# A change to a kernel

A Trainium2 kernel in raw Bass. Each change is traced through the code before it is run; then its result is given, and at the end why.

## The inputs

From the reference program:

~~~python
kernel_name = 'mk_adj_ffn_d1_adj_r2_e1c5f3'
_drawn_inputs = setup_inputs
def setup_inputs(seed: int=0):
    np.random.seed(seed)
    _w = jnp.asarray
    def _rec_inputs():
        import jax
        import jax.numpy as jnp
        _gk = jax.random.key(seed)
        x = -0.0002928 + 1 * jax.random.normal(jax.random.fold_in(_gk, 1), (4096, 256), jnp.float32)
        _w = (1.0 + jnp.arange(4096, dtype=jnp.float32)) ** (-0.5)
        _w = _w / _w.mean()
        _pij = jnp.clip(0.000976562 * _w[:, None] * _w[None, :], 0.0, 1.0)
        _a = jax.random.uniform(jax.random.fold_in(_gk, 2), (4096, 4096)) < _pij
        _a = jnp.logical_or(_a, jnp.eye(4096, dtype=bool))
        _af = _a.astype(jnp.float32)
        _af = _af * jax.random.uniform(jax.random.fold_in(_gk, 3), (4096, 4096), jnp.float32, 0.05, 1)
        adj = _af
        return (x, adj)
    x, adj = _rec_inputs()
    def _L0_gnn_setup():
        import jax, jax.numpy as jnp
        import numpy as np
        N = 4096
        IN_C = 256
        OUT_C = 256
        key = jax.random.key(seed)
        k1, k2, k3 = jax.random.split(key, 3)
        x = jax.random.normal(k1, (N, IN_C), dtype=jnp.float32)
        adj = jax.random.uniform(k2, (N, N), dtype=jnp.float32)
        w = jax.random.uniform(k3, (IN_C, OUT_C), dtype=jnp.float32)
        return {'x': x, 'adj': adj, 'w': w}
    _L0_gnn_all = _L0_gnn_setup()
    _L0_gnn_in = {k: v for k, v in _L0_gnn_all.items() if k in ('w',)}
    del _L0_gnn_all
    def _L0_ffn_setup():
        import jax, jax.numpy as jnp
        import numpy as np
        B, S, H, E, K = (8, 2048, 256, 8, 2)
        key = jax.random.key(seed)
        ks = jax.random.split(key, 7)
        s_h = 1.0 / np.sqrt(H)
        s_2h = 1.0 / np.sqrt(2 * H)
        return {'x': jax.random.normal(ks[0], (B, S, H), dtype=jnp.float32), 'gate_w': jax.random.uniform(ks[1], (H, E), minval=-s_h, maxval=s_h, dtype=jnp.float32), 'gate_b': jax.random.uniform(ks[2], (E,), minval=-s_h, maxval=s_h, dtype=jnp.float32), 'w1': jax.random.uniform(ks[3], (E, H, 2 * H), minval=-s_h, maxval=s_h, dtype=jnp.float32), 'b1': jax.random.uniform(ks[4], (E, 2 * H), minval=-s_h, maxval=s_h, dtype=jnp.float32), 'w2': jax.random.uniform(ks[5], (E, 2 * H, H), minval=-s_2h, maxval=s_2h, dtype=jnp.float32), 'b2': jax.random.uniform(ks[6], (E, H), minval=-s_2h, maxval=s_2h, dtype=jnp.float32)}
    _L0_ffn_all = _L0_ffn_setup()
    _L0_ffn_in = {k: v for k, v in _L0_ffn_all.items() if k in ('gate_w', 'gate_b', 'w1', 'b1', 'w2', 'b2')}
    del _L0_ffn_all
    return {'x': x, 'adj': adj, 'L0_gnn_w': _L0_gnn_in['w'], 'L0_ffn_gate_w': _L0_ffn_in['gate_w'], 'L0_ffn_gate_b': _L0_ffn_in['gate_b'], 'L0_ffn_w1': _L0_ffn_in['w1'], 'L0_ffn_b1': _L0_ffn_in['b1'], 'L0_ffn_w2': _L0_ffn_in['w2'], 'L0_ffn_b2': _L0_ffn_in['b2']}
def setup_inputs(seed=0):
    import zlib
    import numpy as np
    out = dict(_drawn_inputs(seed))
    spreads = {}
    factors = {'L0_ffn_gate_b': 3.717, 'L0_ffn_b1': 8.0, 'L0_ffn_b2': 7.128}
    for name, (base, spread) in spreads.items():
        noise = np.random.default_rng([zlib.crc32(name.encode()), seed]).standard_normal(out[name].shape)
        drawn = base * np.exp(spread * noise) if base else spread * noise
        out[name] = jnp.asarray(drawn.astype(out[name].dtype))
    for name, factor in factors.items():
        out[name] = (out[name] * factor).astype(out[name].dtype)
    return out
~~~

## The kernel

This version passes the check below. Parts that the changes do not touch are left out, as marked.

~~~python
from contextlib import ExitStack
import concourse.bass as bass
from concourse import mybir
F32 = mybir.dt.float32
F32R = mybir.dt.float32r
BF16 = mybir.dt.bfloat16
I32 = mybir.dt.int32
U32 = mybir.dt.uint32
ALU = mybir.AluOpType
ACT = mybir.ActivationFunctionType
AX = mybir.AxisListType
P = 128
N = 4096
C = 256
KC = C // P
NT = N // P
BW = 512
SUB = BW // P
NB = N // BW
RING = 5
SPARE = 4
YT = 2
SLOT = SUB * BW
GUESS = float(0x5F3759DF)
NATURAL = [1, 2, 3, 4, 4, 4, 4, 4]
ORDER = [(0, 0), (1, 0), (2, 0), (3, 0), (1, 1), (2, 1), (3, 1), (0, 1), (2, 2), (3, 2), (0, 2), (1, 2),
# ... lines 27 to 31 left out
CUTS = [[{0}, {1, 2, 3}, {4, 5, 6, 7}], [{0, 1}, {2, 3}, {4, 5, 6, 7}], [{0, 1, 2}, {3, 4, 5, 6, 7}],
        [{0, 1, 2, 3}, {4, 5, 6, 7}], [{0, 1, 2, 3, 4}, {5, 6, 7}], [{0, 1, 2, 3, 4, 5}, {6, 7}],
        [{0, 1, 2, 3, 4, 5, 6}, {7}], [{0, 1, 2, 3, 4, 5, 6, 7}]]
PIECES_AT = [None, (1, 2, 2, 3, 3, 3), (4, 5, 6, 7, 7), (8, 9, 10, 11), (13, 14, 16, 18), (20, 21, 23, 24),
             (26, 28, 30, 32), (33, 34, 36, 37)]
SPARE_UNTIL = (4, 4, 6, 6)
TWO_HALVES = 42
EPS = 1e-5
E = 8
F = 512
KF = F // P
SLOTS = 2 * NT + E - 1
FAR = 3.0e38
CW = 2 * NT
NOTE = 2
PAGES = E * NT
MATRICES = [(0, 0, "both"), (0, 1, "both"), (0, 2, "both"), (0, 3, "both"), (0, 4, "both"), (0, 5, "both"),
            (0, 6, "both"), (0, 7, "both"), (1, 4, "both"), (1, 5, "both"), (1, 0, "both"), (1, 1, "both"),
            (1, 6, "both"), (1, 7, "both"), (1, 3, "both"), (1, 2, "both")]
STAGED = [0, 1, 2, 3, 4, 5, 0, 1, 2, 3, 4, 5, 0]
BETWEEN = [(41, 42, 43), (41, 43, 44), (45, 46, 47)]
RAWS = 2
TOGETHER = 8
LEAVES = (42, 45, 48, 50, 53, 56, 60)
ROUTES = [(7, 6), (5, 4), (1,), (0,), (3,), (2,)]
BY_POOL = (7, 8, 9, 10, 11)
AFTER = ((3, 4, 5, 6), (12, 13, 14, 15))
STAGES = 6
BIASES = 15
SLOT_HOTS = 7
WHOLE = float(2 ** 23)
NOTES = 3
READY = 41
WIDTHS = dict(ident=P, before=P, lane=P, tile=SLOTS, expert=E, step=NT, column=CW, row=1)
def const_slices():
    at, out = 0, {}
    for name, width in WIDTHS.items():
        out[name] = slice(at, at + width)
        at += width
    return out, at
class Chain:
    def __init__(self, eng, sem):
        self.eng, self.sem, self.n = eng, sem, 0
    def step(self, ins):
        self.n += 1
        ins.then_inc(self.sem, 1)
        self.eng.wait_ge(self.sem, self.n)
class Piece:
    def __init__(self, t, runs):
        self.t, self.runs = t, runs
        self.width = runs[0][2]
class Block:
    def __init__(self, i, j):
        self.i, self.j = i, j
        self.diagonal = i == j
        self.sums = j < NATURAL[i]
        self.first = self.closes = False
class Group:
    def __init__(self, i, blocks, whole, ends):
        self.i, self.blocks, self.whole, self.ends = i, blocks, whole, ends
class Unit:
    def __init__(self, u, tile, count):
        self.u, self.tile, self.count = u, tile, count
class Route:
    def __init__(self, u, tile, count, last):
        self.u, self.tile, self.count, self.last = u, tile, count, last
        self.at = 0
def pieces_of(t):
    at, width = NATURAL[t] * BW, N - NATURAL[t] * BW
    tiles = [t * SUB + r for r in range(SUB)]
    out = []
    while width >= SLOT // 2 + BW:
        big = min(SLOT, width)
        out += [Piece(t, [(n, at, big)]) for n in tiles]
        at, width = at + big, width - big
    if width:
        together = max(1, SLOT // width)
        out += [Piece(t, [(n, at, width) for n in tiles[k:k + together]]) for k in range(0, SUB, together)]
    return out
class Plan:
    def __init__(self):
# ... lines 113 to 127 left out
        for n, g in enumerate(self.groups):
            g.n = n
            g.blocks[0].first, g.blocks[-1].closes = True, True
        for g in sorted(groups, key=lambda g: g.blocks[0].n):
            halves = range(2 if g.blocks[-1].n >= TWO_HALVES else 3)
# ... lines 133 to 141 left out
        self.units = [Unit(u, g.i * SUB, SUB) for u, g in enumerate(self.ending[:-1])]
# ... lines 143 to 151 left out
    def scripted(self):
        end = self.mult[-1].n
        steps = range(-1, end + 1)
        evicts, inside, after = ({n: [] for n in steps} for _ in range(3))
        late = []
        for g in self.groups:
            if g is not self.ending[-1]:
                (evicts[g.blocks[-1].n + 2] if g.blocks[-1].n + 2 <= end else late).append(("evict", g))
        loads = {n: [] for n in steps}
        for b in self.mult:
# ... lines 162 to 171 left out
        for t in range(1, NB):
            for p, n in zip(self.pieces[t], PIECES_AT[t], strict=True):
                pieces[n].append(p)
        columns = {}
# ... lines 176 to 196 left out
        for n, steps_of in enumerate(BETWEEN):
            for kind, at in zip(("fetch", "high", "low"), steps_of, strict=True):
                (notes_at if kind == "fetch" else inside)[at].append((kind, n))
        first = list(self.pieces[0])
# ... lines 201 to 232 left out
    def numbered(self):
# ... lines 234 to 272 left out
        self.runs_by = [sum(len(p.runs) for ps_ in self.pieces[:t + 1] for p in ps_) for t in range(NB)]
        late = sorted(range(RING), key=lambda s: -free_at[holders[s]])
        place = {old: new for new, old in enumerate(late)}
        for kind, what in self.script:
            if kind in ("piece", "load") and what.slot < RING:
                what.slot = place[what.slot]
        self.holders = [holders[k] for k in late] + holders[RING:]
def graph_layer(nc, ctx, x, adj, adj_rows, w, gate_w, gate_b, b1, b2, const, rows, notes, sums, consts, at_const, acc,
                ids, dst, gates, tile_expert, due, raw, weights, spare, b1a, b2a):
    plan = Plan()
    units, routes, ending = plan.units, plan.routes, plan.ending
    end = plan.mult[-1]
    def sb(name, shape, dt=F32, ctx=ctx):
        return ctx.enter_context(nc.sbuf_tensor(name, shape, dt))
    def ps(name, shape):
        return ctx.enter_context(nc.psum_tensor(name, shape, F32))
    def sem(name):
        return ctx.enter_context(nc.semaphore(name))
    flat = "p t c -> p (t c)"
    w1r, w1l, w2r = weights.w1r, weights.w1l, weights.w2r
    zr = w1r.rearrange("p e k f -> p (e k f)").rearrange("p (t c) -> p t c", c=C)
# ... lines 294 to 344 left out
    w_raw, xht = sum_v[:, 1, :, 0:C], sum_v[:, 2, :, :]
    ident = consts[:, at_const["ident"]]
    def ring(k):
        return raw[:, k, :, :] if k < RING else spare[k - RING][:, :, :]
    def dinv(tile):
        return roots[:, tile // SUB, 0, tile % SUB:tile % SUB + 1]
    def both(tile):
        return roots[:, tile // SUB, 1, tile % SUB:tile % SUB + 1]
    kept = RING - (STAGES - 2) // 2
    zeros = eb[:, 0, :]
    room = xe[:, :, :, :].rearrange("p h t c -> p (h t c)")
    paged = room[:, 0:P * NOTE * PAGES // P].rearrange("p (c r) -> p c r", c=PAGES // P)
    owner = room[:, P * NOTE * PAGES // P:P * NOTE * PAGES // P + PAGES // P * SLOTS].rearrange("p (c q) -> p c q", q=SLOTS)
    room = room[:, P * NOTE * PAGES // P + PAGES // P * SLOTS:]
    hots_at = E * NT + 4 * E
    def lane_hot(n):
        if n < 8:
            return eb[:, n // 2, n % 2 * P:(n % 2 + 1) * P]
        return xh[:, n // 4 % 2, 2 + n // 2 % 2, n % 2 * P:(n % 2 + 1) * P]
    def slot_hot(n):
        at = hots_at + n % SLOT_HOTS * 2 * SLOTS
        return room[:, at:at + 2 * SLOTS].rearrange("p (d q) -> p d q", d=2)
    ps_prod = ps("ps_prod", [P, 2, SUB, C])
    ps_x = ps("ps_x", [P, 2, BW])
    ps_y = ps("ps_y", [P, 2, BW])
    halves = [ps_prod[:, 0], ps_prod[:, 1], ps_x.rearrange("p h (a c) -> p (h a) c", c=C)]
    xt_parts = [ps_x.rearrange("p h i -> p (h i)"), ps_prod[:, 1].rearrange(flat)]
    y_parts = [ps_y.rearrange("p h i -> p (h i)"), ps_prod[:, 0].rearrange(flat)]
    ps_gate = ps_y[:, 0, 0:NT * E].rearrange("p (t e) -> p t e", e=E)
    ps_deg = ps_y[:, 1, 0:NT]
    ps_rank = ps_y[:, 1, NT:NT + NT * E].rearrange("p (t e) -> p t e", e=E)
    ps_slots = ps_x[:, 0, 0:(NOTE + 2) * SLOTS].rearrange("p (k q) -> p k q", q=SLOTS)
    ps_new = ps_y[:, 1, NT + NT * E:NT + NT * E + E]
    const_loaded = sem("const_loaded")
    w_loaded = sem("w_loaded")
    gate_loaded = sem("gate_loaded")
    x_loaded = [sem(f"x_loaded{i}") for i in range(NB)]
    raw_loaded = [sem(f"raw_loaded{i}") for i in range(RING + SPARE)]
    ones_set = sem("ones_set")
    means_set = sem("means_set")
    w_mean = sem("w_mean")
    w_centred = sem("w_centred")
    w_high = sem("w_high")
    w_low = sem("w_low")
    v_step = sem("v_step")
    moments_ready = sem("moments_ready")
    xt_made = sem("xt_made")
    xt_high = sem("xt_high")
    xt_low = sem("xt_low")
    y_made = sem("y_made")
# ... lines 395 to 404 left out
    pair_done = sem("pair_done")
    acc_added = sem("acc_added")
    e_made = sem("e_made")
    relu_made = sem("relu_made")
# ... lines 409 to 420 left out
    owner_ready = sem("owner_ready")
    slots_made = sem("slots_made")
    hots_made = sem("hots_made")
    hots_used = sem("hots_used")
    x2_stored = [sem(f"x2_stored{i}") for i in range(2)]
    last_stored = [sem("last_rows_stored"), sem("last_x2_stored")]
    tables_set = sem("tables_set")
    number_set = sem("number_set")
    diff_ready = sem("diff_ready")
    exp_ready = sem("exp_ready")
    mask_ready = sem("mask_ready")
    guess_ready = sem("guess_ready")
    p_step = sem("p_step")
    rank_made = sem("rank_made")
    place_ready = sem("place_ready")
    note_ready = sem("note_ready")
    weights_loaded = [sem(f"weights_loaded{n}") for n in range(len(MATRICES))]
    weights_high = sem("weights_high")
    low_by_v = sem("low_by_v")
    low_by_p = sem("low_by_p")
    b_loaded = sem("b_loaded")
    x_strip = x.rearrange("(b t p) c -> b p t c", t=SUB, p=P)
    def of_unit(ap, unit):
        return ap[unit.tile * P:(unit.tile + unit.count) * P, :].rearrange("(t p) c -> p t c", p=P)
    def pairs_by(u):
        return sum(v.count for v in units[:u]) // YT
    def added_by(unit):
        return len(plan.groups) + unit.u - (len(units) - 2) if unit.count == YT else ending[unit.u].n + 1
    def sent_by(u):
        return 16 * 2 * sum(v.count for v in routes[u % NOTES:u:NOTES])
    def low_by(n):
        mine = [k for k in range(n + 1) if MATRICES[k][2] != "high" and (k in BY_POOL) == (n in BY_POOL)]
        return low_by_p if n in BY_POOL else low_by_v, len(mine)
    def stage_of(n):
        early = len(BETWEEN)
        if n < early:
            return sum_v[:, 0 if n >= RAWS else n], -1 if n < RAWS else n - 2 if n == RAWS else n - 1
        k = STAGED[n - early]
        where = ring_end[:, k] if k < STAGES - 2 else sum_v[:, k - STAGES + 2]
        before = [early + m for m in range(n - early) if STAGED[m] == k]
        return where, before[-1] if before else -1 if k < STAGES - 2 else early - 1
    def staged(n):
        where = stage_of(n)[0]
        return where if len(where.shape) == 2 else where.rearrange("p h i -> p (h i)")
    def let_go(eng, n):
        if MATRICES[n][2] == "high":
            eng.wait_ge(weights_high, n + 1)
        else:
            eng.wait_ge(*low_by(n))
    def fetch(eng, n):
        src = matrix(n)[0]
        eng.dma_start(staged(n).rearrange("p (k f) -> p k f", f=src.shape[1]), src.rearrange("(p k) f -> p k f", p=P)
                      ).then_inc(weights_loaded[n], 16)
    def rows_gone(eng, n):
        second, e, _ = MATRICES[n]
        for unit in units if second else ():
            if unit.tile // SUB == e:
                stored = (last_stored[1], 16 * 2) if unit in units[-2:] else (x2_stored[unit.u % 2], 16 * (unit.u // 2 + 1))
                eng.wait_ge(*stored)
                eng.wait_ge(xh_ready, unit.u + 1)
    def parts_free(e):
        return end.n if e // (E // 4) % 2 == 0 else end.n + 1
    def matrix(n):
        second, e, what = MATRICES[n]
        src = (weights.w2 if second else weights.w1)[e]
        parts_of = (weights.w2r, weights.w2l) if second else (weights.w1r, weights.w1l)
        high, low = (v[:, e].rearrange("p k f -> p (k f)") for v in parts_of)
        return src, passing[:, 1] if what == "low" else high, low
    block = ctx.enter_context(nc.Block())
    @block.sync
    def _(sp):
        def load_x(unit):
            if unit.u >= 2:
                sp.wait_ge(x2_ready, unit.u - 1)
            sp.dma_start(xe[:, unit.u % 2, 0:unit.count, :], of_unit(x, unit)).then_inc(xe_loaded[unit.u % 2], 16)
        def store(unit):
            sp.wait_ge(x2_ready, unit.u + 1)
            if unit.u >= 2:
                sp.wait_ge(x2_stored[unit.u % 2], 16 * (unit.u // 2))
            else:
                sp.wait_ge(cleared, 16 * (1 + PAGES // P))
            sp.dma_start(of_unit(sums, unit), acc[:, unit.tile:unit.tile + unit.count, :]
                         ).then_inc(x2_stored[unit.u % 2], 16)
            sp.wait_ge(xh_ready, unit.u + 1)
            sp.dma_start(of_unit(rows, unit), xh[:, unit.u % 2, 0:unit.count, :]
                         ).then_inc(rows_stored[unit.u % 2], 16)
        def free(slot_user):
            if isinstance(slot_user, Piece):
                sp.wait_ge(summed_a, slot_user.n_run)
            elif slot_user:
                sp.wait_ge(a_low, slot_user.n + 1)
                if slot_user.sums:
                    sp.wait_ge(summed_v, slot_user.n_sum)
        for kind, b in plan.script:
# ... lines 515 to 529 left out
            if kind == "z" and b == NB - 1:
                sp.dma_start(gw[:, :, :], gate_w.rearrange("(p k) e -> p k e", p=P)).then_inc(gate_loaded, 16)
                sp.dma_start(gb[:, 0, :], gate_b.partition_broadcast(P)).then_inc(gate_loaded, 16)
            if kind == "x_again":
                sp.wait_ge(z_low, NT)
# ... lines 535 to 537 left out
                if b.u + 2 < len(units):
                    load_x(units[b.u + 2])
                store(b)
            if kind == "fetch":
                if stage_of(b)[1] >= 0:
                    let_go(sp, stage_of(b)[1])
                else:
                    sp.wait_ge(deg_made, max(plan.columns_by))
                fetch(sp, b)
        for n in range(len(BETWEEN), len(MATRICES)):
            older = stage_of(n)[1]
            if older >= 0:
                let_go(sp, older)
            elif STAGED[n - len(BETWEEN)] >= STAGES - 2:
                sp.wait_ge(deg_made, max(plan.columns_by))
            elif STAGED[n - len(BETWEEN)] % 2 == 0:
                free(plan.holders[kept + STAGED[n - len(BETWEEN)] // 2])
            fetch(sp, n)
            if n == BIASES:
                for k in range(kept):
                    free(plan.holders[k])
                sp.dma_start(b1a[:, :, :], b1.rearrange("e f -> (e f)").partition_broadcast(P)).then_inc(b_loaded, 16)
                sp.dma_start(b2a[:, :, :], b2.rearrange("e f -> (e f)").partition_broadcast(P)).then_inc(b_loaded, 16)
        sp.wait_ge(b_loaded, 32)
        for q in range(2):
            sp.wait_ge(rows_stored[q], 16 * len(units[:-2][q::2]))
            sp.wait_ge(x2_stored[q], 16 * len(units[:-2][q::2]))
            sp.wait_ge(last_stored[q], 16 * 2)
    @block.gpsimd
    def _(pool):
        pool.memset(means[:, :], 1.0 / C).then_inc(means_set, 1)
        pool.memset(ones[:, :], 1.0).then_inc(ones_set, 1)
        pool.memset(ones_b[:, :], 1.0).then_inc(tables_set, 1)
        pool.wait_ge(const_loaded, 16)
        pool.tensor_copy(before_b[:, :], consts[:, at_const["before"]]).then_inc(tables_set, 1)
        lane, paged_by = consts[:, at_const["row"]], Chain(pool, p_step)
        paged_by.step(pool.tensor_scalar(page_of[:, 0:1], lane, float(NT), None, ALU.is_ge))
        for k in range(2, P // NT):
            paged_by.step(pool.tensor_scalar(page_of[:, 1:2], lane, float(NT * k), None, ALU.is_ge))
            paged_by.step(pool.tensor_tensor(page_of[:, 0:1], page_of[:, 0:1], page_of[:, 1:2], ALU.add))
        paged_by.step(pool.tensor_scalar(page_of[:, 1:2], page_of[:, 0:1], float(P // NT), None, ALU.add))
        paged_by.step(pool.tensor_scalar(page_at[:, :], page_of[:, 0:1], -float(NT), lane, ALU.mult, ALU.add))
        paged_by.step(pool.tensor_scalar(follows[:, :], page_at[:, :], 1.0, None, ALU.is_ge))
        for k in range(0, SLOTS + 1, 2):
            paged_by.step(pool.memset(before_it[:, max(k - 1, 0):min(k + 1, SLOTS)], 8.0 * k))
# ... lines 583 to 587 left out
        def send_notes(route, part):
            pool.wait_ge(place_ready, route.u + 1)
            pool.wait_ge(note_ready, route.u + 1)
            for n in range(part * SUB, (part + 1) * SUB):
                for k in range(2):
                    to = place[:, route.u % NOTES, k, n:n + 1].bitcast(U32)
                    pool.indirect_dma_start(notes, bass.IndirectOffsetOnAxis(ap=to, axis=0),
                                            note[:, route.u % NOTES, k, n, :], None).then_inc(notes_sent[route.u % NOTES], 16)
        def row_roots(unit):
            step = paged_by.step
            pool.wait_ge(guess_ready, unit.u + 1)
            a, r, tmp = (rp[:, k, 0:unit.count] for k in range(3))
            out = rstd[:, unit.u % 2, 0:unit.count]
            for n in range(3):
                step(pool.tensor_tensor(tmp, r, r, ALU.mult))
                step(pool.tensor_tensor(tmp, tmp, a, ALU.mult))
                step(pool.tensor_scalar(tmp, tmp, -0.5, 1.5, ALU.mult, ALU.add))
                step(pool.tensor_tensor(r if n < 2 else out, tmp, r, ALU.mult))
            step(pool.tensor_tensor(tmp, mv[:, unit.tile:unit.tile + unit.count, 0], out, ALU.mult))
            pool.tensor_scalar(shift[:, unit.u % 2, 0:unit.count], tmp, -1.0, None, ALU.mult).then_inc(shift_ready, 1)
        def low_part(n):
            _, high, low = matrix(n)
            pool.wait_ge(weights_high, n + 1)
            rows_gone(pool, n)
            pool.tensor_tensor(low, staged(n), high.bitcast(F32), ALU.subtract).then_inc(low_by_p, 1)
# ... lines 613 to 634 left out
    def _(act):
        def x_high_part(t):
            act.wait_ge(xt_made, t + 1)
            if t >= 2:
                act.wait_ge(y_made, t - 1)
            act.activation(xtr[:, t % 2, :], xt_parts[t % 2], ACT.Copy).then_inc(xt_high, 1)
        def y_copy(t):
            act.wait_ge(moments_ready, t + 1)
            act.wait_ge(y_made, t + 1)
            act.activation(acc[:, t * SUB:(t + 1) * SUB, :].rearrange(flat), y_parts[t % 2],
                           ACT.Copy).then_inc(y_copied, 1)
        def sum_rows(p):
            act.wait_ge(raw_loaded[p.slot], 16 * p.load)
            line = ring(p.slot).rearrange("p a i -> p (a i)")
            for k, (tile, at, width) in enumerate(p.runs):
                run = line[:, k * width:(k + 1) * width]
                far = int(at > NATURAL[p.t] * BW)
                act.activation(run, run, ACT.Copy, accum_out=sum_a[:, tile, far:far + 1]).then_inc(summed_a, 1)
        def a_high_part(b):
            act.wait_ge(raw_loaded[b.slot], 16 * b.load)
            if b.n >= 2:
                act.wait_ge(block_done, b.n - 1)
            act.activation(ar[:, b.n % 2, :, :], ring(b.slot), ACT.Copy).then_inc(a_high, 1)
        def z_high_part(t):
            act.wait_ge(y_copied, t + 1)
# ... lines 660 to 668 left out
            for n in range(t * SUB, (t + 1) * SUB):
                act.activation(zr[:, n, :], acc[:, n, :], ACT.Copy, scale=both(n)).then_inc(z_high, 1)
        def exps(unit):
            act.wait_ge(acc_added, added_by(unit))
            if unit.u:
                act.wait_ge(x2_ready, unit.u)
            else:
                act.wait_ge(cleared, 16 * (1 + PAGES // P))
            for n in range(unit.tile, unit.tile + unit.count):
                last = act.activation(eb[:, n - unit.tile, :], acc[:, n, :], ACT.Exp, scale=dinv(n))
            last.then_inc(e_made, 1)
        def relus(unit):
            act.wait_ge(e_made, unit.u + 1)
            for n in range(unit.tile, unit.tile + unit.count):
                last = act.activation(acc[:, n, :], acc[:, n, :], ACT.Relu, scale=dinv(n))
            last.then_inc(relu_made, 1)
        def normalise_rows(unit):
            act.wait_ge(shift_ready, min(unit.u + 1, len(units) - 1))
            if unit.u >= 2:
                act.wait_ge(rows_stored[unit.u % 2], 16 * (unit.u // 2))
                act.wait_ge(xh_turned, pairs_by(unit.u - 1))
            half, skip = (unit.u % 2, 0) if unit not in units[-2:] else (1, unit.tile - units[-2].tile)
            for k in range(unit.count):
                at = slice(skip + k, skip + k + 1)
                last = act.activation(xh[:, unit.u % 2, k, :].rearrange("p (c f) -> p f c", c=KC),
                                      acc[:, unit.tile + k, :].rearrange("p (f c) -> p f c", c=KC), ACT.Identity,
                                      bias=shift[:, half, at], scale=rstd[:, half, at])
            last.then_inc(xh_ready, 1)
        def turned_rows(unit):
            for q in range(unit.count // YT):
                m = pairs_by(unit.u) + q
                act.wait_ge(xh_turned, m + 1)
                if m >= 2:
                    act.wait_ge(logits_made, m - 1)
                act.activation(xht[:, m % 2, :], ps_x[:, m % 2, :], ACT.Copy).then_inc(xht_ready, 1)
        def weigh(unit):
            act.wait_ge(diff_ready, unit.u + 1)
            here = slice(unit.at, unit.at + unit.count)
            act.activation(col[:, 1, here], col[:, 0, here], ACT.Exp).then_inc(exp_ready, 1)
        def high_part(n):
            _, high, _ = matrix(n)
            second, e, what = MATRICES[n]
            act.wait_ge(weights_loaded[n], 16)
            if what == "low":
                act.wait_ge(*low_by(n - 1))
                act.wait_ge(weights_high, n)
            elif second:
                act.wait_ge(block_done, parts_free(e))
            else:
                act.wait_ge(block_done, 1 + max(b.n for b in plan.mult if b.j == e))
            act.activation(high, staged(n), ACT.Copy).then_inc(weights_high, 1)
        act.wait_ge(w_centred, 1)
        act.activation(wr[:, :, :], w_raw[:, :, :], ACT.Copy).then_inc(w_high, 1)
        for kind, b in plan.script:
            if kind == "turned_x":
# ... lines 724 to 730 left out
            if kind == "z":
                z_high_part(b)
            if kind == "exp":
                exps(b)
            if kind == "relu":
                relus(b)
            if kind == "norm":
                normalise_rows(b)
            if kind == "turned" and b is not units[-3]:
                turned_rows(b)
            if kind == "weigh":
                weigh(b)
            if kind == "high":
                high_part(b)
        def store_x2(unit):
            act.wait_ge(x2_ready, unit.u + 1)
            act.dma_start(of_unit(sums, unit), acc[:, unit.tile:unit.tile + unit.count, :]
                          ).then_inc(last_stored[1], 16)
        def store_rows(unit):
            act.wait_ge(xh_ready, unit.u + 1)
            act.dma_start(of_unit(rows, unit), xh[:, unit.u % 2, 0:unit.count, :]).then_inc(last_stored[0], 16)
        left, right = units[-2:]
        late = iter(range(len(BETWEEN), len(MATRICES)))
        exps(left)
        relus(left)
        turned_rows(units[-3])
        exps(right)
        relus(right)
        high_part(next(late))
        store_x2(left)
        high_part(next(late))
        high_part(next(late))
        store_x2(right)
        high_part(next(late))
        normalise_rows(left)
        normalise_rows(right)
        weigh(routes[-2])
        turned_rows(left)
        turned_rows(right)
        store_rows(left)
        store_rows(right)
        for n in range(3):
            high_part(next(late))
        weigh(routes[-1])
        for n in late:
            high_part(n)
    @block.vector
    def _(dve):
        chain = Chain(dve, v_step)
        step = chain.step
        def inverse_root(out, a, r, tmp, ready=None):
            step(dve.tensor_scalar(r.bitcast(I32), a.bitcast(I32), -0.5, GUESS, ALU.mult, ALU.add))
            for n in range(3):
                step(dve.scalar_tensor_tensor(tmp, r, -0.5, r, ALU.mult, ALU.mult))
                step(dve.tensor_tensor(tmp, tmp, a, ALU.mult))
                last = dve.scalar_tensor_tensor(r if n < 2 else out, tmp, 1.5, r, ALU.add, ALU.mult)
                if n < 2 or not ready:
                    step(last)
            if ready:
                last.then_inc(ready, 1)
        def moments(first, count, ready=None):
            for k in range(count):
                last = dve.bn_stats(stats[:, k, :], acc[:, first + k, :])
            step(last)
            for k in range(count):
                last = dve.bn_aggr(mv[:, first + k, :], stats[:, k, :])
            if ready:
                last.then_inc(ready, 1)
            else:
                step(last)
        def centre_w():
            dve.wait_ge(w_mean, 1)
            for k in range(KC):
                last = dve.tensor_tensor(w_raw[:, k, :], w_raw[:, k, :], ps_prod[:, 0, 0, :], ALU.subtract)
            last.then_inc(w_centred, 1)
        def x_low_part(t):
            dve.wait_ge(xt_high, t + 1)
            dve.tensor_tensor(xtl[:, t % 2, :], xt_parts[t % 2], xtr[:, t % 2, :].bitcast(F32),
                              ALU.subtract).then_inc(xt_low, 1)
        def sum_block(b):
            dve.wait_ge(raw_loaded[b.slot], 16 * b.load)
            near, far, out = ring(b.slot)[:, 0:2, :], ring(b.slot)[:, 2:4, :], sum_v[:, b.i % 3, :, :]
            if b.older_sum:
                dve.wait_ge(summed_v, b.older_sum)
                step(dve.tensor_tensor(out, out, near, ALU.add))
                dve.tensor_tensor(out, out, far, ALU.add).then_inc(summed_v, 1)
            else:
                if b.i >= 3 and NATURAL[b.i - 3]:
                    dve.wait_ge(deg_made, plan.columns_by[b.i - 3])
                dve.tensor_tensor(out, near, far, ALU.add).then_inc(summed_v, 1)
        def a_low_part(b):
            dve.wait_ge(a_high, b.n + 1)
            dve.tensor_tensor(al[:, b.n % 2, :, :], ring(b.slot), ar[:, b.n % 2, :, :].bitcast(F32),
                              ALU.subtract).then_inc(a_low, 1)
# ... lines 825 to 842 left out
        def z_low_part(t):
            for n in range(t * SUB, (t + 1) * SUB):
                dve.wait_ge(z_high, n + 1)
                dve.scalar_tensor_tensor(zl[:, n, :], acc[:, n, :], both(n), zr[:, n, :].bitcast(F32),
                                         ALU.mult, ALU.subtract).then_inc(z_low, 1)
        def evict(g):
            dve.wait_ge(block_done, g.blocks[-1].n + 1)
            if g.n:
                dve.wait_ge(acc_added, g.n)
            if g.whole:
                for k in range(SUB):
                    n = g.i * SUB + k
                    last = dve.scalar_tensor_tensor(acc[:, n, :], acc[:, n, :], both(n), halves[g.half][:, k, :],
                                                    ALU.mult, ALU.add)
                last.then_inc(acc_added, 1)
            else:
                out = acc[:, g.i * SUB:(g.i + 1) * SUB, :]
                dve.tensor_tensor(out, halves[g.half], out, ALU.add).then_inc(acc_added, 1)
        def evict_pair(q):
            g = ending[-1]
            if q == 0:
                dve.wait_ge(pair_done, 1)
                dve.wait_ge(acc_added, g.n)
            else:
                dve.wait_ge(block_done, end.n + 1)
            out = acc[:, g.i * SUB + q * YT:g.i * SUB + (q + 1) * YT, :]
            dve.tensor_tensor(out, halves[g.half][:, q * YT:(q + 1) * YT, :], out, ALU.add).then_inc(acc_added, 1)
        def x2(unit):
            dve.wait_ge(relu_made, unit.u + 1)
            a = acc[:, unit.tile:unit.tile + unit.count, :]
            step(dve.scalar_tensor_tensor(a, eb[:, 0:unit.count, :], 1.0, a, ALU.min, ALU.add))
            dve.wait_ge(xe_loaded[unit.u % 2], 16 * (unit.u // 2 + 1))
            dve.scalar_tensor_tensor(a, a, -1.0, xe[:, unit.u % 2, 0:unit.count, :], ALU.add, ALU.add
                                     ).then_inc(x2_ready, 1)
        def roots_of_last():
            tiles = slice(units[-2].tile, units[-2].tile + SUB)
            dve.wait_ge(xh_ready, len(units) - 3)
            step(dve.tensor_scalar(rs[:, 2, 0:SUB], mv[:, tiles, 1], EPS, None, ALU.add))
            inverse_root(rstd[:, 1, :], rs[:, 2, 0:SUB], rs[:, 0, 0:SUB], rs[:, 1, 0:SUB])
            dve.scalar_tensor_tensor(shift[:, 1, :], mv[:, tiles, 0], -1.0, rstd[:, 1, :], ALU.mult, ALU.mult
                                     ).then_inc(shift_ready, 1)
# ... lines 884 to 949 left out
        def rank(unit):
            here, tiles = slice(unit.at, unit.at + unit.count), slice(unit.tile, unit.tile + unit.count)
            dve.wait_ge(rank_made, unit.u + 1)
            step(dve.tensor_tensor(lg[:, here, :], ps_rank[:, tiles, :],
                                   region[:, 0:1, :].broadcast_to([P, unit.count, E]), ALU.add))
            last = dve.tensor_tensor(region[:, 0, :], region[:, 0, :], ps_new, ALU.add)
            if unit is routes[-2]:
                last = last.then_inc(place_ready, 1)
                dve.wait_ge(place_ready, unit.u + 1)
            else:
                step(last)
# ... lines 961 to 996 left out
        def owners():
            pick = room[:, E * NT:E * NT + 4 * E].rearrange("p (c k e) -> p c k e", c=2, k=2)
            step(dve.tensor_tensor(pick, page_hot[:, :, :].unsqueeze(2).broadcast_to([P, 2, 2, E]),
                                   ex[:, 0:2, :].unsqueeze(1).broadcast_to([P, 2, 2, E]), ALU.mult))
            step(dve.tensor_reduce(find[:, 0:2, :], pick, AX.X, ALU.add))
            step(dve.tensor_scalar(find[:, 2, :], find[:, 0:2, 0], page_at[:, :], None, ALU.add))
            step(dve.tensor_tensor(find[:, 3, :], find[:, 2, :], find[:, 0:2, 1], ALU.is_ge))
            step(dve.scalar_tensor_tensor(find[:, 2, :], find[:, 3, :], float(P), find[:, 2, :], ALU.mult, ALU.add))
            for k in range(2):
                last = dve.tensor_scalar(owner[:, k, :], consts[:, at_const["tile"]], find[:, 2, k:k + 1], None, ALU.is_equal)
            last.then_inc(owner_ready, 1)
        def tables():
            lane = consts[:, at_const["row"]]
            dve.wait_ge(slots_made, 1)
            dve.tensor_scalar(ids[:, :], ps_slots[:, 0, :], float(N), float(N - 1), ALU.add, ALU.min)
            step(dve.tensor_scalar(owner[:, 0, :], ps_slots[:, 0, :], 0.0, lane, ALU.is_equal, ALU.mult))
            dve.scalar_tensor_tensor(dst[:, :], ps_slots[:, 0, :], float(N), owner[:, 0, :], ALU.add, ALU.add)
            dve.tensor_copy(gates[:, :], ps_slots[:, 1, :])
            dve.tensor_copy(tile_expert[0:1, :], ps_slots[0:1, 2, :])
            dve.scalar_tensor_tensor(due[0:1, :], ps_slots[0:1, 3, :], -16.0, before_it[:, :], ALU.mult, ALU.add)
        def low_part(n):
            _, high, low = matrix(n)
            dve.wait_ge(weights_high, n + 1)
            rows_gone(dve, n)
            dve.tensor_tensor(low, staged(n), high.bitcast(F32), ALU.subtract).then_inc(low_by_v, 1)
# ... lines 1022 to 1074 left out
    def _(pe):
        def transposes(t):
            pe.wait_ge(x_loaded[t], 16)
            if t >= 2:
                pe.wait_ge(xt_low, t - 1)
            for i in range(SUB):
                for k in range(KC):
                    at_ = (i * KC + k) * P
                    last = pe.transpose(xt_parts[t % 2][:, at_:at_ + P], acc[:, t * SUB + i, k * P:(k + 1) * P], ident)
            last.then_inc(xt_made, 1)
        def y_tiles(t):
# ... lines 1086 to 1088 left out
            for i in range(SUB):
                for k in range(KC):
                    at_ = (i * KC + k) * P
                    hi, lo = (v[:, t % 2, at_:at_ + P] for v in (xtr, xtl))
                    for q, (lhs, rhs) in enumerate(((hi, wr), (hi, wl), (lo, wr))):
                        last = pe.matmul(y_parts[t % 2][:, i * C:(i + 1) * C], lhs, rhs[:, k, :],
                                         start=(i % 2 == 0 and k == 0 and q == 0), stop=(k == KC - 1 and q == 2),
                                         skip_group_check=True)
            last.then_inc(y_made, 1)
        def column_sums(t):
            pe.wait_ge(summed_v, plan.sums_by[t])
            if plan.columns_by[t] == 1:
                pe.wait_ge(ones_set, 1)
                pe.wait_ge(y_copied, NB)
            for i in range(SUB):
                for h in range(2):
                    last = pe.matmul(ps_deg[:, t * SUB + i:t * SUB + i + 1], sum_v[:, t % 3, h, i * P:(i + 1) * P],
                                     ones[:, :], start=(h == 0), stop=(h == 1))
            last.then_inc(deg_made, 1)
        def partial(b, sub, i):
            hi, lo = (v[:, b.n % 2, sub, i * P:(i + 1) * P] for v in (ar, al))
            mh, ml = (v[:, b.j * SUB + sub, :] for v in (zr, zl))
            for q, (lhs, rhs) in enumerate(((hi, mh), (hi, ml), (lo, mh))):
                last = pe.matmul(halves[b.group.half][:, i, :], lhs, rhs,
                                 start=(b.first and sub == 0 and i % 2 == 0 and q == 0),
                                 stop=(b.closes and sub == SUB - 1 and q == 2), skip_group_check=True)
            return last
        def product(b):
            pe.wait_ge(a_low, b.n + 1)
            if b.first and b.group.before:
                pe.wait_ge(acc_added, b.group.before.n + 1)
            if b is end:
                for q in range(2):
# ... lines 1122 to 1132 left out
        def turn_rows(unit):
            pe.wait_ge(xh_ready, unit.u + 1)
            if unit.u == 0:
                pe.wait_ge(acc_added, plan.third + 1)
            for q in range(unit.count // YT):
                m = pairs_by(unit.u) + q
                if m >= 2:
                    pe.wait_ge(xht_ready, m - 1)
                for i in range(YT):
                    for k in range(KC):
                        at_ = (i * KC + k) * P
                        last = pe.transpose(ps_x[:, m % 2, at_:at_ + P],
                                            xh[:, unit.u % 2, q * YT + i, k * P:(k + 1) * P], ident)
                last.then_inc(xh_turned, 1)
        def row_logits(unit):
            if unit.chosen:
                pe.wait_ge(mask_ready, unit.chosen)
            for q in range(unit.count // YT):
                m = pairs_by(unit.u) + q
                pe.wait_ge(xht_ready, m + 1)
                for i in range(YT):
                    for k in range(KC):
                        at_ = (i * KC + k) * P
                        last = pe.matmul(ps_gate[:, unit.tile + q * YT + i, :], xht[:, m % 2, at_:at_ + P],
                                         gw[:, k, :], start=(k == 0), stop=(k == KC - 1), skip_group_check=True)
                last.then_inc(logits_made, 1)
        def ranks(unit):
            n, seen = unit.count, mask[:, unit.u % 2, :, :]
            out = ps_rank[:, unit.tile:unit.tile + n, :]
            pe.wait_ge(mask_ready, unit.u + 1)
            if unit.u == 0:
                pe.wait_ge(tables_set, 2)
            else:
                pe.wait_ge(place_ready, unit.u)
            pe.matmul(out, before_b[:, :], seen[:, 0:n, :], start=True, stop=False, skip_group_check=True)
            for k in range(n - 1):
                pe.matmul(out[:, k + 1:n, :], ones_b[:, :], seen[:, k:k + 1, :].broadcast_to([P, n - 1 - k, E]),
                          start=False, stop=(k == n - 2), skip_group_check=True)
            for k in range(n):
                last = pe.matmul(ps_new, ones_b[:, :], seen[:, k, :], start=(k == 0), stop=(k == n - 1),
                                 skip_group_check=True)
            last.then_inc(rank_made, 1)
        pe.wait_ge(w_loaded, 16)
        pe.wait_ge(means_set, 1)
        for k in range(KC):
            last = pe.matmul(ps_prod[:, 0, 0, :], means[:, :], w_raw[:, k, :], start=(k == 0), stop=(k == KC - 1))
        last.then_inc(w_mean, 1)
        pe.wait_ge(const_loaded, 16)
        for kind, b in plan.script:
            if kind == "turned_x":
                transposes(b)
            if kind == "y":
                if b == 0:
                    pe.wait_ge(w_low, 1)
                if b == 1:
                    pe.wait_ge(w_centred, 1)
                y_tiles(b)
            if kind == "columns" and NATURAL[b]:
                column_sums(b)
            if kind == "product":
                product(b)
            if kind == "turn":
                turn_rows(b)
            if kind == "logit":
                if b.u == 0:
                    pe.wait_ge(gate_loaded, 32)
                row_logits(b)
            if kind == "rank":
                ranks(b)
        for unit in units[-2:]:
            turn_rows(unit)
        ranks(routes[-2])
        for unit in units[-2:]:
            row_logits(unit)
        ranks(routes[-1])
        def place_own(route):
            for n in range(route.at * 2, (route.at + route.count) * 2):
                pe.wait_ge(hots_made, n + 1)
                pe.matmul(ps_slots[:, 0:NOTE, :], lane_hot(n), slot_hot(n), start=(n == 0), stop=False,
                          skip_group_check=True).then_inc(hots_used, 1)
        for route in routes[-2:]:
            place_own(route)
        pe.wait_ge(owner_ready, 1)
        for k in range(2):
            for c in range(PAGES // P):
                pe.matmul(ps_slots[0:1, NOTE + k, :], page_of[:, c:c + 1] if k == 0 else follows[:, :], owner[:, c, :],
                          start=False, stop=(c == PAGES // P - 1), skip_group_check=True)
        pe.wait_ge(notes_loaded, 16)
        for k in range(NOTE):
            for c in range(PAGES // P):
                last = pe.matmul(ps_slots[:, k, :], paged[:, c, :].rearrange("p (r d) -> p d r", d=NOTE)[:, k, :],
                                 owner[:, c, :], start=False, stop=(c == PAGES // P - 1), skip_group_check=True)
        last.then_inc(slots_made, 1)
class Weights:
    def __init__(self, nc, ctx, w1, w2):
        self.nc, self.ctx, self.w1, self.w2 = nc, ctx, w1, w2
    def tensor(self, name, chunks, width):
        return self.ctx.enter_context(self.nc.sbuf_tensor(name, [P, E, chunks, width], F32R))
class TileExperts:
    def __init__(self, eng, table, first, end):
        self.eng, self.table, self.first, self.end, self.known = eng, table, first, end, {}
    def around(self, n, q):
        self.n, self.q = n, q
        return self
    def of(self, step):
        n = self.n + step
        if n not in self.known:
            self.known[n] = self.eng.value_load(self.table[0:1, bass.ds(self.q + step, 1)], min_val=0,
                                                max_val=E - 1)
        return self.known[n]
    def ahead(self):
        if self.first <= self.n + 1 < self.end:
            self.of(1)
def experts(nc, ctx, b1a, b2a, rows, sums, consts, at, ids, dst, gates, tile_expert, due, weights, out):
    def sb(name, shape, dt=F32):
        return ctx.enter_context(nc.sbuf_tensor(name, shape, dt))
    def ps(name, shape):
        return ctx.enter_context(nc.psum_tensor(name, shape, F32))
    def sem(name):
        return ctx.enter_context(nc.semaphore(name))
    UNROLL = 16
    RG = 4
    AHEAD = 2
# ... lines 1256 to 1285 left out
    def is_int(q):
        return isinstance(q, int)
# ... lines 1288 to 1300 left out
    def all_added(eng):
        eng.wait_ge(added[0], 16 * ((SLOTS + 1) // 2))
        eng.wait_ge(added[1], 16 * (SLOTS // 2))
    @block.sync
    def _(sp):
        all_added(sp)
        sp.dma_start(out[0:N // 2, :], sums[0:N // 2, :]).then_inc(out_stored, 16)
        sp.wait_ge(out_stored, 16 * 2)
    @block.gpsimd
    def _(pool):
        def gather(q):
            if q >= RG:
                pool.wait_ge(xg_turned, q - RG + 1)
            pool.indirect_dma_start(xg[:, q % RG, :], None, rows,
                                    bass.IndirectOffsetOnAxis(ap=ids[:, q:q + 1].bitcast(U32), axis=0)
                                    ).then_inc(xg_loaded[q % RG], 16)
        def add(q):
            if 1 <= q < 3:
                pool.wait_ge(added[1 - q % 2], 16 * ((q + 1) // 2))
            if q >= 3:
                seen = pool.value_load(due[0:1, q:q + 1], min_val=16, max_val=8 * (SLOTS + 1))
                pool.wait_ge(added[1 - q % 2], seen)
                pool.tensor_tensor(passed[:, q:q + 1], gates[0:1, q:q + 1], gates[0:1, q:q + 1], ALU.mult)
            pool.wait_ge(yo_ready, q + 1)
            pool.indirect_dma_start(sums, bass.IndirectOffsetOnAxis(ap=dst[:, q:q + 1].bitcast(U32), axis=0),
                                    yo[:, q % 2, :], None, compute_op=ALU.add).then_inc(added[q % 2], 16)
# ... lines 1327 to 1334 left out
    def _(act):
        def stage(q, k4, known):
            k = k4 % 2
            if not is_int(q) or q + 1 < SLOTS:
                act.wait_ge(xg_turned, q + 2)
                if not is_int(q) or q >= 0:
                    act.wait_ge(h_made, q + 1)
                act.activation(xgr[:, :], ps_xt[:, 0, 0:C], ACT.Copy).then_inc(xg_high, 1)
            if not is_int(q) or 0 <= q < SLOTS:
                act.wait_ge(h_turned, q + 1)
# ... lines 1345 to 1390 left out
        ident = consts[:, at["ident"]]
# ... lines 1392 to 1437 left out
def graph_then_experts(nc, x, adj, adj_rows, w, gate_w, gate_b, w1, b1, w2, b2, const, out):
    at, width = const_slices()
    rows = nc.dram_tensor("rows", [N, C], F32, kind="Internal").ap()
    notes = nc.dram_tensor("notes", [PAGES * P, NOTE], F32, kind="Internal").ap()
    sums = nc.dram_tensor("sums", [N + P, C], F32, kind="Internal").ap()
    with ExitStack() as whole:
        def sb(ctx, name, shape, dt=F32):
            return ctx.enter_context(nc.sbuf_tensor(name, shape, dt))
# ... lines 1446 to 1466 left out
        b1a = sb(whole, "b1a", [P, E, F])
# ... lines 1468 to 1473 left out
def constants():
    import numpy as np
    lane = np.arange(P)
    table = dict(ident=np.eye(P), before=lane[:, None] < lane[None, :], lane=lane, tile=np.arange(SLOTS),
                 expert=np.arange(E), step=P * np.arange(NT), column=1 + np.arange(CW), row=lane[:, None])
    parts = [np.broadcast_to(table[name], (P, width)) for name, width in WIDTHS.items()]
    return np.ascontiguousarray(np.concatenate(parts, 1).astype(np.float32))
def kernel(**inputs):
# ... lines 1482 to 1493 left out
    args = [nc.dram_tensor(name, v.shape, mybir.dt.from_np(v.dtype), kind="ExternalInput").ap()
            for name, v in arrays.items()]
    args.append(nc.dram_tensor("out_0", (N, C), F32, kind="ExternalOutput").ap())
# ... lines 1497 to 1500 left out
~~~

## The check

Each version is built for the chip and then run in the instruction-level simulator with its race detector on. The run must end, and the outputs must be finite and agree with the reference within bounds. A version can fail by a data race, a semaphore race, a deadlock, NaN or inf, wrong values, a read of memory that it has not written, or a refusal by the build. The simulator fills memory that was never written with NaN and refuses most reads of bytes that still belong to an earlier tile.

## Change 1, to the kernel above

~~~diff
--- before.py
+++ after.py
@@ -57,7 +57,8 @@
 BY_POOL = (7, 8, 9, 10, 11)
 AFTER = ((3, 4, 5, 6), (12, 13, 14, 15))
 STAGES = 6
-BIASES = 15
+BIASES = 8
+FROM = 32
 SLOT_HOTS = 7
 WHOLE = float(2 ** 23)
 NOTES = 3
@@ -370,6 +371,7 @@
     halves = [ps_prod[:, 0], ps_prod[:, 1], ps_x.rearrange("p h (a c) -> p (h a) c", c=C)]
     xt_parts = [ps_x.rearrange("p h i -> p (h i)"), ps_prod[:, 1].rearrange(flat)]
     y_parts = [ps_y.rearrange("p h i -> p (h i)"), ps_prod[:, 0].rearrange(flat)]
+    spread_at = [ps_prod[:, k // 2, k % 2 * 2:k % 2 * 2 + 2, :].rearrange(flat) for k in range(4)]
     ps_gate = ps_y[:, 0, 0:NT * E].rearrange("p (t e) -> p t e", e=E)
     ps_deg = ps_y[:, 1, 0:NT]
     ps_rank = ps_y[:, 1, NT:NT + NT * E].rearrange("p (t e) -> p t e", e=E)
@@ -439,6 +441,9 @@
     low_by_v = sem("low_by_v")
     low_by_p = sem("low_by_p")
     b_loaded = sem("b_loaded")
+    b1_loaded = sem("b1_loaded")
+    b1_spread = sem("b1_spread")
+    b1_kept = sem("b1_kept")
     x_strip = x.rearrange("(b t p) c -> b p t c", t=SUB, p=P)
     def of_unit(ap, unit):
         return ap[unit.tile * P:(unit.tile + unit.count) * P, :].rearrange("(t p) c -> p t c", p=P)
@@ -556,9 +561,10 @@
             if n == BIASES:
                 for k in range(kept):
                     free(plan.holders[k])
-                sp.dma_start(b1a[:, :, :], b1.rearrange("e f -> (e f)").partition_broadcast(P)).then_inc(b_loaded, 16)
+                sp.dma_start(b1a[0:FROM, :, :], b1.rearrange("e f -> (e f)").partition_broadcast(FROM)
+                             ).then_inc(b1_loaded, 16)
                 sp.dma_start(b2a[:, :, :], b2.rearrange("e f -> (e f)").partition_broadcast(P)).then_inc(b_loaded, 16)
-        sp.wait_ge(b_loaded, 32)
+        sp.wait_ge(b_loaded, 16)
         for q in range(2):
             sp.wait_ge(rows_stored[q], 16 * len(units[:-2][q::2]))
             sp.wait_ge(x2_stored[q], 16 * len(units[:-2][q::2]))
@@ -749,6 +755,9 @@
         def store_rows(unit):
             act.wait_ge(xh_ready, unit.u + 1)
             act.dma_start(of_unit(rows, unit), xh[:, unit.u % 2, 0:unit.count, :]).then_inc(last_stored[0], 16)
+        def keep_bias(e):
+            act.wait_ge(b1_spread, e + 1)
+            act.activation(b1a[:, e, :], spread_at[e % 4], ACT.Copy).then_inc(b1_kept, 1)
         left, right = units[-2:]
         late = iter(range(len(BETWEEN), len(MATRICES)))
         exps(left)
@@ -759,9 +768,10 @@
         high_part(next(late))
         store_x2(left)
         high_part(next(late))
-        high_part(next(late))
+        keep_bias(0)
         store_x2(right)
-        high_part(next(late))
+        for e in range(1, 4):
+            keep_bias(e)
         normalise_rows(left)
         normalise_rows(right)
         weigh(routes[-2])
@@ -769,9 +779,11 @@
         turned_rows(right)
         store_rows(left)
         store_rows(right)
-        for n in range(3):
+        for n in range(4):
             high_part(next(late))
         weigh(routes[-1])
+        for e in range(4, E):
+            keep_bias(e)
         for n in late:
             high_part(n)
     @block.vector
@@ -1199,6 +1211,16 @@
                 row_logits(b)
             if kind == "rank":
                 ranks(b)
+        def spread_bias(e):
+            if e == 0:
+                pe.wait_ge(b1_loaded, 16)
+                pe.wait_ge(acc_added, added_by(units[-1]))
+            if e >= 4:
+                pe.wait_ge(b1_kept, e - 3)
+            pe.matmul(spread_at[e % 4], ident[0:FROM, 0:1].broadcast_to([FROM, P]), b1a[0:FROM, e, :], start=True, stop=True
+                      ).then_inc(b1_spread, 1)
+        for e in range(E):
+            spread_bias(e)
         for unit in units[-2:]:
             turn_rows(unit)
         ranks(routes[-2])
~~~

### Trace

**Step 1. The hunks.**
- Constants: `BIASES` goes from 15 to 8, and `FROM = 32` is new.
- `spread_at`: four views of `ps_prod`, each [128, 512] fp32.
- Three new semaphores: `b1_loaded`, `b1_spread`, `b1_kept`.
- SP: at n = 8 it loads `b1a[0:32]` on `b1_loaded` and `b2a` on `b_loaded`. The tail wait drops from 32 to 16.
- ACT: new `keep_bias(e)` copies PSUM to `b1a[:, e, :]`. Of the late `high_part` calls, two stay before `normalise_rows` instead of four, four follow `store_rows` instead of three, and the rest follow `weigh(routes[-1])` and `keep_bias(4..7)`.
- PE: `spread_bias(0..7)` is placed after the script and before the last `turn_rows`.

**Step 2. Banks and shapes.** `ps_prod` is [128, 2, 4, 256] fp32, 8 KiB per partition, or four banks. `spread_at[0]` takes half 0 tiles 0 and 1 (bytes 0 to 2047), `[1]` half 0 tiles 2 and 3, `[2]` and `[3]` likewise in half 1. Each matmul writes 512 fp32, the one-bank limit stated in the Trainium skill's PSUM page. The stationary operand is [32, 128], the moving one [32, 512], both fp32 in SBUF from partition 0. The column step of 0 in `broadcast_to([FROM, P])` lies in the free dimension, while dim 0 keeps one row per step. No rule given refuses this.

**Step 3. Value of the product.** `ident[p, 0]` is 1 at p = 0 and 0 for p = 1..31. The output for every m is 1·b1a[0, e, f] plus 31 products by zero with finite bias values. Are those 31 rows written? `b1a[0:FROM, :, :]` is filled by `partition_broadcast(FROM)`, so all 32 are, and PE waits `b1_loaded` ≥ 16, the full count of the one DMA on it. Partitions 32..127 are not read before `keep_bias` writes them. The result is each bias row on 128 partitions, as the old load gave.

**Step 4. Is `ps_prod` still in use at e = 0?** PE waits `acc_added` for `added_by(units[-1])`. That unit takes the first branch if its count is 2: len(groups) + (len−1) − (len−2) = len(groups) + 1. Each group but the last adds one at `evict`, and `evict_pair` adds two, giving len(groups) − 1 + 2, the same number. So every DVE read of the accumulators has finished. The x transposes and the y matmuls use these banks only in the opening phase. Each `start=True` clears its whole bank's bits, with nothing live to lose.

**Step 5. Bank reuse between PE and ACT.** e = 0..3 fill four different banks. e = 4 waits `b1_kept` ≥ 1, set by `keep_bias(0)`, the reader of the same bank. e = 7 waits 4, set by `keep_bias(3)`. `keep_bias(e)` waits `b1_spread` ≥ e + 1. PE increments in matmul order and ACT in FIFO order, so each count names one event. While ACT copies a bank, PE writes others, `ps_x` or `ps_y`. No same-bank pair is left unordered.

**Step 6. `b1a` written in place.** `keep_bias(e)` overwrites partitions 0..31 of row e, which matmul e reads. Its wait on `b1_spread` follows that matmul's completion, and the DMA precedes the matmul. Later matmuls read other rows. Is the bias memory free at n = 8? The sizes (16 + 8 KiB) match three 8 KiB ring slots, and `kept = 5 − 2 = 3`. The `free(plan.holders[k])` loop for k = 0..2 moves along with the DMAs. The allocation lines are left out, but the printed guard travels unchanged.

**Step 7. Does SP reach n = 8 in time?** n = 3..6 use `STAGED` 0..3 and take `free(...)` of the ring end. n = 7 and n = 8 use stages 4 and 5, with older matrix 2, whose low part is scheduled at script step 47. The first fetch that needs a late high part is n = 9 (stage 0, older 3). So 8 is the last position before a dependence on the reordered ACT calls. `free(holders[0..2])` needs `a_low` and `summed_*`, all from the script. SP issues the load without ACT's tail.

**Step 8. Cycle between PE and ACT.** ACT runs `turned_rows(units[-3])`, both `exps` and `relus`, high 3, high 4, then `keep_bias(0)`. PE's script can need `xht_ready` of units[-3], produced before that. Then spreads 0..3 run, `keep_bias(0..3)` drain them, and spreads 4..7 need only those four. PE moves to `turn_rows`, which needs `xh_ready` from `normalise_rows`, issued after `keep_bias(3)`. `keep_bias(4..7)` come later, with their spreads already issued. This closes.

**Step 9. Moved high parts.** Late numbers start at 3. High 5 and 6 now follow `weigh(routes[-2])`; 5, 6, 7, 8 precede `weigh(routes[-1])`; 9 onward follow it. Could DVE wait in `low_part(5)` before producing `shift_ready` or `diff_ready` for routes[-2]? That would be a cycle. DVE's tail is left out. `AFTER` has two groups, (3..6) and (12..15); the passing ACT order already puts 12..15 behind `weigh(routes[-1])`, so the second group follows that route's `diff_ready`. The position of the first group against routes[-2] is not printed, so this stays unsettled. For the pool, matrix 9 now comes after `weigh(routes[-1])`; its tail is also left out.

**Step 10. Waits removed.** `b_loaded` now has one DMA, so 16 is its full count. The b1 load is awaited by PE. `keep_bias(4..7)` precede further `high_part` calls on ACT's FIFO queue, whose `weights_high` counts are awaited by low parts; the expert phase is a later block.

**Step 11. Weighing.** Data, bank and count checks close. The riskiest new access is the write of `b1a` over the rows a matmul reads, closed by `act.wait_ge(b1_spread, e + 1)`. What remains is a possible deadlock through DVE's unprinted order of `low_part(5)`, which no printed line shows. The forecast is a pass, with deadlock as the main alternative.

Verdict before the run: it passes the check (chance of passing: 73 in 100).

### Result

The version passed the check. It also gave the right result on a Trainium2 chip.

## Why change 1 passed

A near version read memory that it had not written, or went out of bounds:

~~~text
RuntimeError: Attempt to read data for sbuf tensor b1a (id: 22) accessed memory that's potentially conflicting with
  - raw (line 1466, 
~~~

From that version to this one:

~~~diff
--- before.py
+++ after.py
@@ -562,5 +562,6 @@
                 for k in range(kept):
                     free(plan.holders[k])
-                sp.dma_start(b1a[0:1, :, :], b1.rearrange("(o e) f -> o e f", o=1)).then_inc(b1_loaded, 16)
+                sp.dma_start(b1a[0:FROM, :, :], b1.rearrange("e f -> (e f)").partition_broadcast(FROM)
+                             ).then_inc(b1_loaded, 16)
                 sp.dma_start(b2a[:, :, :], b2.rearrange("e f -> (e f)").partition_broadcast(P)).then_inc(b_loaded, 16)
         sp.wait_ge(b_loaded, 16)
~~~

`spread_bias` reads 32 partitions: `ident[0:FROM, 0:1].broadcast_to([FROM, P])` against `b1a[0:FROM, e, :]`. Only row 0 counts in value, since column 0 of `ident` is 1 at partition 0 and 0 at 1 to 31, but the matmul still reads all 32 rows of `b1a`.

The line that keeps this right is the load into `b1a[0:FROM, :, :]` with `partition_broadcast(FROM)`. It writes all 32 rows, and `pe.wait_ge(b1_loaded, 16)` waits for its full count.

The near version loaded only `b1a[0:1, :, :]`. The printed difference leaves the matmul alone, so it read rows 1 to 31 before anything had written them under that name. The message names a read of `b1a` whose bytes potentially conflict with `raw`, the block ring. It does not name the instruction; the first `spread_bias` matmul is the likely reader.

The deciding rule comes from the check and the message: the simulator refuses most reads of bytes that still belong to an earlier tensor, here even of rows that the matmul multiplies by zero. What the chip would give for the near version is not shown.

The later in-place write is ordered by `act.wait_ge(b1_spread, e + 1)`.

The trace in hindsight. The forecast was right. Step 3 decided it: it asked whether "those 31 rows" are written and closed it with the 32-row load.

Step 7 has two false statements. "n = 3..6 use STAGED 0..3 and take `free(...)`": only n = 3 and n = 5, with even stages, call it. "8 is the last position before a dependence on the reordered ACT calls": n = 9 and 10 wait on matrices 3 and 4, whose high parts still precede `keep_bias(0)`; the first to wait on a moved one is n = 11, on matrix 5.

Step 9 rested on left-out lines of DVE and the pool. The pass shows that their order makes no deadlock. Step 8 lists `turned_rows(units[-3])` before both `exps` and `relus`; in the code `exps(left)` and `relus(left)` come first, which does not change its conclusion. Steps 6 and 7 also relied on unprinted allocation and script lines.

To carry over. When a matmul spreads one row by a one-hot stationary operand, check that every partition it reads was written under that tensor's name, rows multiplied by zero included, above all where the tensor shares bytes with an older one.
